# A change to a kernel

A Trainium2 kernel in Tile for eight cores. Each change is traced through the code before it is run; then its result is given, and at the end why.

## The inputs

From the reference program:

~~~python
kernel_name = 'mk_decoder_preln_d1_seqx_r4_27b6a4'
~~~

The reference program's inputs, by name, type and shape, before any split over the cores:

~~~text
x: bfloat16 [64, 128, 256]
ctx_1024: bfloat16 [64, 128, 256]
fside_Bx1xSxS2_0: bfloat16 [64, 1, 128, 128]
L0_attn_Wq: bfloat16 [256, 256]
L0_attn_bq: bfloat16 [256]
L0_attn_Wk: bfloat16 [256, 256]
L0_attn_bk: bfloat16 [256]
L0_attn_Wv: bfloat16 [256, 256]
L0_attn_bv: bfloat16 [256]
L0_attn_Wo: bfloat16 [256, 256]
L0_attn_bo: bfloat16 [256]
L0_xattn_Wq: bfloat16 [1024, 256]
L0_xattn_Wk: bfloat16 [1024, 256]
L0_xattn_Wv: bfloat16 [1024, 256]
L0_xattn_Wo: bfloat16 [256, 1024]
L0_ffn_w1: bfloat16 [1024, 256]
L0_ffn_b1: bfloat16 [1024]
L0_ffn_w2: bfloat16 [256, 1024]
L0_ffn_b2: bfloat16 [256]
~~~

## The kernel

This version passes the check below. Parts that the changes do not touch are left out, as marked.

~~~python
import numpy as np
from concourse import bass, mybir
from concourse.libnrt import PhysicalAddress
from concourse.replica_groups import get_dma_mask_from_physical, logical_to_physical_core_id
dt = mybir.dt
AF = mybir.ActivationFunctionType
ALU = mybir.AluOpType
AX = mybir.AxisListType
BF, F32, F16 = dt.bfloat16, dt.float32, dt.float16
B = 8
MAGIC = 1536.0
CORES = ("core_a", "core_b", "hbm")
def input_shard_spec():
    return {
        "x": (CORES, None, None),
        "ctx_1024": (CORES, None, None),
        "fside_Bx1xSxS2_0": (CORES, None, None, None),
    }
class View:
    def __init__(self, tile, arr, p0, p1, chain):
        self.tile, self.arr, self.p0, self.p1, self.chain = tile, arr, p0, p1, chain
    @property
    def shape(self):
        return (self.p1 - self.p0,) + self.arr.shape[1:]
    def __getitem__(self, idx):
        t = idx if isinstance(idx, tuple) else (idx,)
        a, b, _ = t[0].indices(self.p1 - self.p0)
        return View(self.tile, self.arr[(slice(None),) + t[1:]], self.p0 + a, self.p0 + b, self.chain + [("__getitem__", (idx,), {})])
    def rearrange(self, pattern, **sizes):
        lhs, rhs = [_groups(s) for s in pattern.split("->")]
        known = dict(sizes)
        for g, n in zip(lhs, self.arr.shape):
            rest = 1
            for x in g:
                rest *= known.get(x, 1)
            for x in g:
                if x not in known:
                    known[x] = n // rest
        shape = []
        for g in rhs:
            n = 1
            for x in g:
                n *= known[x]
            shape.append(n)
        return View(self.tile, self.arr.reshape(shape), self.p0, self.p1, self.chain + [("rearrange", (pattern,), sizes)])
    def unsqueeze(self, i):
        return View(self.tile, np.expand_dims(self.arr, i), self.p0, self.p1, self.chain + [("unsqueeze", (i,), {})])
    def to_broadcast(self, shape):
        return View(self.tile, np.broadcast_to(self.arr, (1,) + tuple(shape[1:])), self.p0, self.p1, self.chain + [("to_broadcast", (shape,), {})])
    def real(self):
        r = self.tile.get()
        for m, a, k in self.chain:
            r = getattr(r, m)(*a, **k)
        return r
    def region(self):
        u = np.unique(self.arr)
        return (self.p0, self.p1, int(u[0]), int(u[-1]), u)
# ... lines 58 to 70 left out
def _overlap(a, b):
    if a[0] >= b[1] or b[0] >= a[1] or a[2] > b[3] or b[2] > a[3]:
        return False
    if len(a[4]) == a[3] - a[2] + 1 and len(b[4]) == b[3] - b[2] + 1:
        return True
    return bool(np.intersect1d(a[4], b[4], assume_unique=True).size)
class Lazy:
    def __init__(self, make, shape, dtype, key=None, slots=0, psum=False):
        self.make, self.shape, self.dtype, self.key, self.slots, self.psum = make, list(shape), dtype, key, slots, psum
        self.obj = None
        self.acc = []
        self.left = 0
        self.done = 0
    def get(self):
        if self.obj is None:
            self.obj = self.make()
        return self.obj
    def full(self):
        n = 1
        for x in self.shape[1:]:
            n *= x
        return View(self, np.arange(n).reshape([1] + self.shape[1:]), 0, self.shape[0], [])
    def __getitem__(self, idx):
        return self.full()[idx]
class Pool_:
    def __init__(self, rec, pool, bufs, psum=False, lazy=True):
        self.rec, self.pool, self.bufs, self.psum, self.lazy = rec, pool, bufs, psum, lazy
    def tile(self, shape, dtype, name, tag=None, bufs=None):
        kw = {"name": name}
        if tag:
            kw["tag"] = tag
        if bufs:
            kw["bufs"] = bufs
        make = lambda: self.pool.tile(shape, dtype, **kw)
        if not self.lazy:
            t = Lazy(make, shape, dtype, psum=self.psum)
            t.get()
            return t
        return Lazy(make, shape, dtype, (id(self), tag or name), bufs or self.bufs, self.psum)
def _res(x):
    if isinstance(x, View):
        return x.real()
    if isinstance(x, Lazy):
        return x.get()
    return x
LAT = {"PE": 240.0, "ACT": 190.0, "DVE": 145.0, "POOL": 130.0, "DMA": 0.0}
PATIENCE = 300.0
class Recorder:
    def __init__(self):
        self.on = False
        self.ops = []
        self.prio = 0.0
        self.event = 0
    def engine(self, name, real):
        rec = self
        class E:
            def __getattr__(self, meth):
                def call(*a, **k):
                    if rec.on:
                        return rec.add(name, real, meth, a, k)
                    return getattr(real, meth)(*[_res(x) for x in a], **{q: _res(x) for q, x in k.items()})
                return call
        return E()
    def arrives(self, view, t):
        self.ops.append(dict(eng="DMA", calls=[], reads=[], writes=[view], dur=t, prio=-1e9, ev=-1))
    def add(self, eng, real, meth, a, k):
        writes, reads = [], []
        names = ["out"] if "out" in k else []
# ... lines 139 to 141 left out
        pos = list(a)
# ... lines 143 to 149 left out
        if eng == "PE" and last and last["eng"] == "PE" and last["ev"] == self.event and last["writes"][0].tile is writes[0].tile:
# ... lines 151 to 159 left out
        self.ops.append(dict(eng=eng, calls=[call], reads=reads, writes=writes, dur=dur, prio=self.prio, ev=self.event, mode=self.mode(k) if eng == "PE" else None))
    def either(self, *alts):
        if not self.on:
            return getattr(alts[0][1], alts[0][2])(**{q: _res(x) for q, x in alts[0][3].items()})
        o = None
        for eng, real, meth, k in alts:
            self.add(eng, real, meth, (), k)
            p = self.ops.pop()
            if o is None:
                o = dict(p, eng=None, alts={})
            o["alts"][eng] = (p["dur"], p["calls"])
        self.ops.append(o)
    @staticmethod
    def mode(k):
        l = k.get("lhsT")
        return l is not None and l.shape[0] == 64
# ... lines 176 to 181 left out
        ps = any(r.tile.psum for r in reads)
# ... lines 183 to 213 left out
    def schedule(self, free0, win):
        ops = self.ops
# ... lines 216 to 251 left out
        def offer(i):
            for e in ops[i].get("alts") or [ops[i]["eng"]]:
                avail[e].append(i)
# ... lines 255 to 279 left out
        while left:
            best = None
            for e in free:
# ... lines 283 to 301 left out
                m = min(c[0] for c in cand)
                c = min((c for c in cand if c[0] <= m + win.get(e, 0.0)), key=lambda c: (c[1], c[2]))
                if best is None or c[0] < best[0]:
                    best = c + (e,)
# ... lines 306 to 311 left out
            for t in otiles[i]:
                if id(t) not in held:
                    held.add(id(t))
                    fl = slots[t.key]
                    fl.remove(min(fl))
            free[e] = finish(i, s)
            left -= 1
        order = sorted((i for i in range(n) if ops[i]["calls"]), key=lambda i: (start[i], i))
        self.end = max(free.values())
        return order, start
    def emit(self, order):
        for i in order:
            for real, meth, a, k in self.ops[i]["calls"]:
                getattr(real, meth)(*[_res(x) for x in a], **{q: _res(x) for q, x in k.items()})
def kernel(tc, ins, outs):
    nc = tc.nc
    rec = Recorder()
    V, S, P, T = rec.engine("DVE", nc.vector), rec.engine("ACT", nc.scalar), rec.engine("POOL", nc.gpsimd), rec.engine("PE", nc.tensor)
    SY = rec.engine("SP", nc.sync)
    out = outs[0]
    pools = []
    def pool(name, bufs, space=None):
        cm = tc.tile_pool(name=name, bufs=bufs, **({"space": space} if space else {}))
        p = cm.__enter__()
        pools.append(cm)
        return p
    rconst = pool("const", 1)
    const = Pool_(rec, rconst, 1, lazy=False)
    wk = Pool_(rec, pool("wk", 3), 3)
    st = Pool_(rec, pool("st", 6), 6)
    big = Pool_(rec, pool("big", 2, bass.MemoryType.PSUM), 2, psum=True)
    sm = Pool_(rec, pool("sm", 4, bass.MemoryType.PSUM), 4, psum=True)
    mid_cm = tc.tile_pool(name="mid", bufs=1)
    mid = Pool_(rec, mid_cm.__enter__(), 1, lazy=False)
    def load(name, shape, ap, eng=SY, dtype=BF):
        t = (const if shape[0] == 1 or shape[1] * (shape[2] if len(shape) > 2 else 1) < 64 else mid).tile(shape, dtype, name=name)
        eng.dma_start(out=t[:], in_=ap)
        return t
    x_sb = mid.tile([128, B, 256], BF, name="x_sb")
    for lo, hi in ((0, 2), (2, 4), (4, 8)):
        SY.dma_start(out=x_sb[:, lo:hi, :], in_=ins["x"][lo:hi].rearrange("b q d -> q b d"))
    r2 = lambda n: ins[n].rearrange("(t p) f -> p t f", p=128)
    col = lambda n: ins[n].rearrange("(t p) -> p t", p=128)
    row = lambda n: ins[n].rearrange("(o f) -> o f", o=1)
    def load_t(name, shape, ap, pl=mid):
        t = pl.tile(shape, BF, name=name)
        SY.dma_start_transpose(out=t[:], in_=ap[:, :])
        return t
# ... lines 360 to 365 left out
    W = {}
# ... lines 367 to 373 left out
    W["oT"] = load_t("xWoT", [128, 8, 256], ins["L0_xattn_Wo"])
    w1T = load_t("w1T", [128, 2, 1024], ins["L0_ffn_w1"], const)
    w2T = load_t("w2T", [128, 8, 256], ins["L0_ffn_w2"], const)
    W["w1T"] = w1T
    b1 = load("b1", [128, 8], col("L0_ffn_b1"))
    b2 = load("b2", [1, 256], row("L0_ffn_b2"))
    S.preload_act_table_set("natural_log_exp_and_others")
    def make_ident(name, dtype):
        t = const.tile([128, 128], dtype, name=name)
        P.memset(t[:], 1.0)
        P.affine_select(out=t[:], in_=t[:], pattern=[[-1, 128]], compare_op=ALU.is_equal, fill=0.0, base=0, channel_multiplier=1)
        return t
    ident = make_ident("ident", BF)
    ident16 = make_ident("ident16", F16)
    ident32 = make_ident("ident32", F32)
    cmask = const.tile([128, 128], F32, name="cmask")
    P.memset(cmask[:], 0.0)
    P.affine_select(out=cmask[:], in_=cmask[:], pattern=[[-1, 128]], compare_op=ALU.is_ge, fill=-1e30, base=0, channel_multiplier=1)
    ones1 = const.tile([1, 128], BF, name="ones1")
    V.memset(ones1[:], 1.0)
    ones1f = const.tile([1, 128], F32, name="ones1f")
    V.memset(ones1f[:], 1.0)
    nc3 = const.tile([128, 3], F32, name="nc3")
    V.memset(nc3[:, 0:2], -1.0)
    V.memset(nc3[:, 2:3], -0.25)
    magic = const.tile([128, 1], F32, name="magic")
    V.memset(magic[:], MAGIC)
    mhalf = const.tile([128, 1], F32, name="mhalf")
    V.memset(mhalf[:], -0.5)
    eps = const.tile([128, 1], F32, name="eps")
    V.memset(eps[:], 1e-5)
    def xcopy(dst, src):
        rec.either(("ACT", nc.scalar, "copy", dict(out=dst, in_=src)), ("DVE", nc.vector, "tensor_copy", dict(out=dst, in_=src)))
    def transposes(dst, blocks, idn, dtype, evac):
        n = len(blocks)
        ps = sm.tile([128, 1024], dtype, name="tp", tag="sm")
        for i, blk in enumerate(blocks):
            T.transpose(ps[:, i * 128:(i + 1) * 128], blk, idn[:])
        src = ps[:, 0:n * 128]
        if len(dst.shape) == 3:
            src = src.rearrange("p (n f) -> p n f", n=n)
        xcopy(dst, src)
    def ln_stats(mv, src):
        s6 = st.tile([128, 6], F32, name="s6")
        V.bn_stats(out=s6[:], in_=src)
        V.bn_aggr(out=mv, in_=s6[:])
    def rstd(dst, var):
        S.activation(dst, var, AF.Ln, bias=eps[:, 0:1])
        S.activation(dst, dst, AF.Exp, scale=-0.5)
    def rstd_p(dst, var):
        P.tensor_scalar(out=dst, in0=var, scalar1=1e-5, scalar2=1.0, op0=ALU.add, op1=ALU.mult)
        P.tensor_tensor(out=dst, in0=dst, in1=mhalf[:, 0:1], op=ALU.pow)
    def nbias(dst, mean, rs, eng=P):
        if eng is V:
            V.scalar_tensor_tensor(out=dst, in0=mean, scalar=-1.0, in1=rs, op0=ALU.mult, op1=ALU.mult)
        else:
            P.tensor_scalar(out=dst, in0=mean, scalar1=rs, scalar2=-1.0, op0=ALU.mult, op1=ALU.mult)
    def ln_apply(dst, src, rs, nbv, eng=P):
        k = dict(out=dst, in0=src, scalar1=rs, scalar2=nbv, op0=ALU.mult, op1=ALU.add)
        if eng is None:
            rec.either(("POOL", nc.gpsimd, "tensor_scalar", k), ("DVE", nc.vector, "tensor_scalar", k))
        else:
            eng.tensor_scalar(**k)
    mv1 = const.tile([128, B, 2], F32, name="mv1")
    rs1 = const.tile([128, B], F32, name="rs1")
    nb1 = const.tile([128, B], F32, name="nb1")
    xn = mid.tile([128, B, 256], BF, name="xn")
    xnT = mid.tile([128, 2, B * 128], BF, name="xnT")
    def ln1(lo, hi):
        hs = slice(lo, hi)
        for b in range(lo, hi):
            ln_stats(mv1[:, b, :], x_sb[:, b, :])
        rstd(rs1[:, hs], mv1[:, hs, 1])
        nbias(nb1[:, hs], mv1[:, hs, 0], rs1[:, hs], V)
        for b in range(lo, hi):
            ln_apply(xn[:, b, :], x_sb[:, b, :], rs1[:, b:b + 1], nb1[:, b:b + 1], V if b < 2 else None)
    def ln1_t(lo, hi):
        n = hi - lo
        ps = sm.tile([128, 2, n * 128], BF, name="tp", tag="sm")
        for k in range(2):
            for i in range(n):
                T.transpose(ps[:, k, i * 128:(i + 1) * 128], xn[:, lo + i, k * 128:(k + 1) * 128], ident[:])
        xcopy(xnT[:, :, lo * 128:hi * 128], ps[:])
    G = mid.tile([128, 2, 256], BF, name="G")
    Wvo = mid.tile([128, 2, 256], BF, name="Wvo")
    u_sb = const.tile([128, 2], F32, name="u_sb")
    v_sb = const.tile([128, 2], BF, name="v_sb")
    c_sb = const.tile([1, 1], BF, name="c_sb")
    bvo = const.tile([1, 256], BF, name="bvo")
    bvo_b = mid.tile([128, 256], F32, name="bvo_b")
    b2_b = const.tile([128, 256], F32, name="b2_b")
    xb = mid.tile([128, B, 256], F32, name="xb")
    def fold(dst, lt, rt):
        ps = sm.tile([128, 512], F32, name="gp", tag="sm")
        for m in range(2):
            for j in range(2):
                T.matmul(ps[:, m * 256:(m + 1) * 256], lhsT=lt[:, j, m * 128:(m + 1) * 128], rhs=rt[:, j, :], start=(j == 0), stop=(j == 1))
        xcopy(dst[:].rearrange("p a b -> p (a b)"), ps[:])
    def fold_qk():
        fold(G, WqT, WkT)
        ps = sm.tile([128, 512], F32, name="up", tag="sm")
        for m in range(2):
            for j in range(2):
# ... lines 477 to 482 left out
        S.copy(out=u_sb[:], in_=ps[:, 0:2])
        S.copy(out=v_sb[:], in_=ps[:, 2:4])
        S.copy(out=c_sb[:], in_=ps[0:1, 4:5])
    def fold_vo():
        fold(Wvo, WvT, Wo)
        ps = sm.tile([128, 512], F32, name="up", tag="sm")
        for j in range(2):
            T.matmul(ps[0:1, 256:512], lhsT=bv[:, j:j + 1], rhs=Wo[:, j, :], start=(j == 0), stop=(j == 1))
        V.tensor_tensor(out=bvo[:], in0=ps[0:1, 256:512], in1=bo[:], op=ALU.add)
        bps = sm.tile([128, 512], F32, name="bvo_ps", tag="sm")
        T.matmul(bps[:, 0:256], lhsT=ones1[:], rhs=bvo[:], start=True, stop=True)
        S.copy(out=bvo_b[:], in_=bps[:, 0:256])
    def mk_b2():
        bps = sm.tile([128, 512], F32, name="b2_ps", tag="sm")
        T.matmul(bps[:, 0:256], lhsT=ones1[:], rhs=b2[:], start=True, stop=True)
        xcopy(b2_b[:], bps[:, 0:256])
    def mk_xb(b):
        P.tensor_tensor(out=xb[:, b, :], in0=x_sb[:, b, :], in1=bvo_b[:], op=ALU.add)
    rr = const.tile([128, B], F32, name="rr")
    TT = mid.tile([128, 2, B * 128], BF, name="TT")
    Vp = mid.tile([128, B, 256], BF, name="Vp")
    def proj(lo, hi):
        n = (hi - lo) * 128
        for m in range(2):
            ps = sm.tile([128, 512], F32, name="Tp", tag="sm")
            for j in range(2):
                T.matmul(ps[:, 0:n], lhsT=G[:, j, m * 128:(m + 1) * 128], rhs=xnT[:, j, lo * 128:hi * 128], start=(j == 0), stop=(j == 1))
            rec.either(("ACT", nc.scalar, "activation", dict(out=TT[:, m, lo * 128:hi * 128], in_=ps[:, 0:n], func=AF.Identity, bias=u_sb[:, m:m + 1])),
                       ("DVE", nc.vector, "tensor_scalar", dict(out=TT[:, m, lo * 128:hi * 128], in0=ps[:, 0:n], scalar1=u_sb[:, m:m + 1], scalar2=None, op0=ALU.add)))
        rrp = sm.tile([128, 512], F32, name="rrp", tag="sm")
        for i in range(hi - lo):
            b = lo + i
            for j in range(2):
                T.matmul(rrp[:, i:i + 1], lhsT=xnT[:, j, b * 128:(b + 1) * 128], rhs=v_sb[:, j:j + 1], start=(j == 0), stop=False)
            T.matmul(rrp[:, i:i + 1], lhsT=ones1[:], rhs=c_sb[:], start=False, stop=True)
        S.activation(rr[:, lo:hi], rrp[:, 0:hi - lo], AF.Copy, scale=1.0 / 16.0)
    def projv(b2):
        ps = sm.tile([128, 512], F32, name="Vpp", tag="sm")
        for bb in range(2):
            b = b2 * 2 + bb
            for j in range(2):
                T.matmul(ps[:, bb * 256:(bb + 1) * 256], lhsT=xnT[:, j, b * 128:(b + 1) * 128], rhs=Wvo[:, j, :], start=(j == 0), stop=(j == 1))
        xcopy(Vp[:, b2 * 2:b2 * 2 + 2, :].rearrange("p a b -> p (a b)"), ps[:])
    Vx = mid.tile([128, B, 16, 65], BF, name="Vx")
    P.memset(Vx[:, :, :, 64:65], 1.0)
    kTs, qTs, x2Ts = {}, {}, {}
    def kpart(b, h):
        if h == 0:
            kTs[b] = wk.tile([128, 8, 128], BF, name="kT", bufs=6)
        ps = sm.tile([128, 512], F32, name="kp", tag="sm")
        for e in range(4):
            ee = 4 * h + e
            for j in range(2):
                T.matmul(ps[:, e * 128:(e + 1) * 128], lhsT=W["kT"][:, j, ee * 128:(ee + 1) * 128], rhs=ctxT[:, j, b * 128:(b + 1) * 128], start=(j == 0), stop=(j == 1))
        xcopy(kTs[b][:, 4 * h:4 * h + 4, :].rearrange("p a b -> p (a b)"), ps[:])
    def vpart(b, h):
        ps = sm.tile([128, 512], F32, name="vp", tag="sm")
        for j in range(2):
            T.matmul(ps[:], lhsT=ctxT[:, j, b * 128:(b + 1) * 128], rhs=W["vT"][:, j, h * 512:(h + 1) * 512], start=(j == 0), stop=(j == 1))
        xcopy(Vx[:, b, 8 * h:8 * h + 8, 0:64], ps[:].rearrange("p (h d) -> p h d", h=8))
    def qpart(b, h):
        if h == 0:
            qTs[b] = wk.tile([128, 8, 128], BF, name="qT")
        ps = sm.tile([128, 512], F32, name="qp", tag="sm")
        for e in range(4):
            ee = 4 * h + e
            for j in range(2):
                T.matmul(ps[:, e * 128:(e + 1) * 128], lhsT=W["qT"][:, j, ee * 128:(ee + 1) * 128], rhs=x2Ts[b][:, j, :], start=(j == 0), stop=(j == 1))
        xcopy(qTs[b][:, 4 * h:4 * h + 4, :].rearrange("p a b -> p (a b)"), ps[:])
    x1 = mid.tile([128, B, 256], F32, name="x1")
    x2 = const.tile([128, B, 256], F32, name="x2")
    xn3T = const.tile([128, 2, B * 128], F16, name="xn3T")
    amax = const.tile([128, B], F32, name="amax")
    def self_steps(b):
        bs = slice(b * 128, (b + 1) * 128)
        ps = sm.tile([128, 512], F32, name="rawp", tag="sm")
        for j in range(2):
            T.matmul(ps[:, 0:128], lhsT=TT[:, j, bs], rhs=xnT[:, j, bs], start=(j == 0), stop=(j == 1))
        raw = wk.tile([128, 128], F32, name="raw", bufs=6)
        rec.either(("ACT", nc.scalar, "activation", dict(out=raw[:], in_=ps[:, 0:128], func=AF.Identity, bias=rr[:, b:b + 1], scale=1.0 / 16.0)),
                   ("DVE", nc.vector, "tensor_scalar", dict(out=raw[:], in0=ps[:, 0:128], scalar1=1.0 / 16.0, scalar2=rr[:, b:b + 1], op0=ALU.mult, op1=ALU.add)))
        yield
        nm = st.tile([128, 3], F32, name="nm")
        wsc = wk.tile([128, 128], F32, name="wsc")
        V.tensor_tensor_reduce(out=wsc[:], in0=raw[:], in1=cmask[:], op0=ALU.add, op1=ALU.max, scale=1.0, scalar=-1e30, accum_out=nm[:, 0:1])
        c64 = wk.tile([128, 64], F32, name="c64")
        crs = wk.tile([128, 32], F32, name="crs")
        r4 = raw[:].rearrange("p (a c) -> p a c", c=4)
        c2 = c64[:].rearrange("p (a c) -> p a c", c=2)
        P.tensor_tensor(out=c2, in0=r4[:, :, 0:2], in1=r4[:, :, 2:4], op=ALU.add)
        P.tensor_tensor(out=crs[:], in0=c2[:, :, 0], in1=c2[:, :, 1], op=ALU.add)
        yield
        m8 = wk.tile([128, 64], F32, name="m8")
        work = wk.tile([128, 128], F32, name="work")
        cur = raw
        for it in range(8):
            V.max(out=m8[:, it * 8:(it + 1) * 8], in_=cur[:])
            if it < 7:
                V.match_replace(out=work[:], in_to_replace=m8[:, it * 8:(it + 1) * 8], in_values=cur[:], imm_value=-1e30)
                cur = work
            yield
        V.tensor_reduce(out=nm[:, 2:3], in_=crs[:], axis=AX.X, op=ALU.max)
        P.tensor_scalar(out=nm[:, 1:2], in0=m8[:, 0:1], scalar1=0.0, scalar2=1.0, op0=ALU.max, op1=ALU.mult)
        sp = wk.tile([128, 128], F32, name="sp")
        V.scalar_tensor_tensor(out=sp[:], in0=raw[:], scalar=m8[:, 63:64], in1=raw[:], op0=ALU.is_ge, op1=ALU.mult)
        nb = st.tile([128, 3], F32, name="nb")
        P.tensor_tensor(out=nb[:], in0=nm[:], in1=nc3[:], op=ALU.mult)
        yield
        z = st.tile([128, 3], F32, name="z")
        pw = wk.tile([128, 128], BF, name="pw")
        psx = wk.tile([128, 128], BF, name="psx")
        pc = wk.tile([128, 32], BF, name="pc")
        S.activation(pw[:], wsc[:], AF.Exp, bias=nb[:, 0:1], accum_out=z[:, 0:1])
        S.activation(psx[:], sp[:], AF.Exp, bias=nb[:, 1:2], accum_out=z[:, 1:2])
        S.activation(pc[:], crs[:], AF.Exp, bias=nb[:, 2:3], scale=0.25, accum_out=z[:, 2:3])
        yield
        rz = st.tile([128, 3], F32, name="rz")
        V.reciprocal(out=rz[:], in_=z[:])
        A = wk.tile([128, 128], BF, name="A")
        A1 = wk.tile([128, 128], F32, name="A1")
        A2 = wk.tile([128, 128], F32, name="A2")
        A3 = wk.tile([128, 128], F32, name="A3")
        P.tensor_scalar(out=A1[:], in0=pw[:], scalar1=rz[:, 0:1], scalar2=1.0 / 3.0, op0=ALU.mult, op1=ALU.mult)
        P.tensor_scalar(out=A2[:], in0=psx[:], scalar1=rz[:, 1:2], scalar2=1.0 / 3.0, op0=ALU.mult, op1=ALU.mult)
        P.tensor_scalar(out=A3[:].rearrange("p (a c) -> p a c", c=4), in0=pc[:].unsqueeze(2).to_broadcast([128, 32, 4]), scalar1=rz[:, 2:3], scalar2=1.0 / 12.0,
                        op0=ALU.mult, op1=ALU.mult)
        P.tensor_tensor(out=A1[:], in0=A1[:], in1=A2[:], op=ALU.add)
        P.tensor_tensor(out=A[:], in0=A1[:], in1=A3[:], op=ALU.add)
        yield
        AT = wk.tile([128, 128], BF, name="AT")
        transposes(AT[:], [A[:]], ident, BF, S)
        yield
        po = sm.tile([128, 512], F32, name="avp", tag="sm")
        T.matmul(po[:, 0:256], lhsT=AT[:], rhs=Vp[:, b, :], start=True, stop=True)
        V.tensor_tensor(out=x1[:, b, :], in0=po[:, 0:256], in1=xb[:, b, :], op=ALU.add)
        yield
        mv = st.tile([128, 2], F32, name="l2mv")
        ln_stats(mv[:], x1[:, b, :])
        yield
        rs = st.tile([128, 1], F32, name="l2rs")
        rstd_p(rs[:], mv[:, 1:2])
        yield
        nbv = st.tile([128, 1], F32, name="l2nb")
        nbias(nbv[:], mv[:, 0:1], rs[:])
        xo = wk.tile([128, 256], BF, name="l2xo")
        ln_apply(xo[:], x1[:, b, :], rs[:, 0:1], nbv[:, 0:1], None)
        yield
        x2Ts[b] = wk.tile([128, 2, 128], BF, name="x2T")
        transposes(x2Ts[b][:], [xo[:, k * 128:(k + 1) * 128] for k in range(2)], ident, BF, S)
    NSELF = 20
    Sp, NM, PX, PT, CN = {}, {}, {}, {}, {}
    def s_part(y):
        b, g = y // 2, y % 2
        sp_ = Sp[y] = big.tile([128, 2, 4, 128], F32, name="sps", tag="big")
        for par in range(2):
            T.matmul(sp_[:, par], lhsT=ident[:], rhs=mask_sb[:, b, :].unsqueeze(1).to_broadcast([128, 4, 128]), start=True, stop=False, skip_group_check=True)
        for j in range(4):
            for par in range(2):
                pr = slice(par * 64, par * 64 + 64)
                T.matmul(sp_[:, par, j, :], lhsT=qTs[b][pr, 4 * g + j, :], rhs=kTs[b][pr, 4 * g + j, :], start=False, stop=False, skip_group_check=True)
        NM[y] = st.tile([128, 8], BF, name="negm")
        V.tensor_reduce(out=NM[y][:], in_=sp_[:].rearrange("p a j k -> p (a j) k"), axis=AX.X, op=ALU.max, negate=True)
    def e_part(y):
        sp_ = Sp.pop(y)
        for par in range(2):
            T.matmul(sp_[:, par], lhsT=ident[:], rhs=NM[y][:, 4 * par:4 * par + 4].unsqueeze(2).to_broadcast([128, 4, 128]), start=False, stop=True, skip_group_check=True)
        PX[y] = wk.tile([128, 2, 4, 128], BF, name="px", bufs=2)
        S.activation(PX[y][:], sp_[:], AF.Exp)
    def t_part(y):
        PT[y] = wk.tile([128, 2, 4, 128], BF, name="pt")
        px = PX.pop(y)
        transposes(PT[y][:].rearrange("p a j k -> p (a j) k"), [px[:, i // 4, i % 4, :] for i in range(8)], ident, BF, S)
    def pv(y):
        b, g = y // 2, y % 2
        if g == 0:
            CN[b] = wk.tile([128, 16, 64], BF, name="cn")
        for q in range(2):
            op = sm.tile([128, 512], F32, name="ops", tag="sm")
            for i in range(4):
                hh = 4 * q + i
                par, j = hh % 2, hh // 2
                T.matmul(op[:, i * 65:i * 65 + 65], lhsT=PT[y][:, par, j, :], rhs=Vx[:, b, 8 * g + hh, :], start=True, stop=True)
            ov = op[:, 0:260].rearrange("p (h d) -> p h d", d=65)
            rz = st.tile([128, 4], F32, name="rzx")
            V.reciprocal(out=rz[:], in_=ov[:, :, 64])
            V.tensor_tensor(out=CN[b][:, 8 * g + 4 * q:8 * g + 4 * q + 4, :], in0=ov[:, :, 0:64],
                            in1=rz[:].unsqueeze(2).to_broadcast([128, 4, 64]), op=ALU.mult)
    WP = {}
    def out_half(b, g):
        cT = wk.tile([128, 4, 128], BF, name="cTh")
        cnf = CN[b][:].rearrange("p h d -> p (h d)")
        transposes(cT[:], [cnf[:, (4 * g + e) * 128:(4 * g + e + 1) * 128] for e in range(4)], ident, BF, S)
        if g == 0:
            WP[b] = sm.tile([128, 512], F32, name="wop", tag="sm")
        for e in range(4):
            T.matmul(WP[b][:, 0:256], lhsT=cT[:, e, :], rhs=W["oT"][:, 4 * g + e, :], start=(g == 0 and e == 0), stop=(g == 1 and e == 3))
        if g == 1:
            V.tensor_tensor(out=x2[:, b, :], in0=WP[b][:, 0:256], in1=x1[:, b, :], op=ALU.add)
    def out_steps(b):
        bs = slice(b * 128, (b + 1) * 128)
        if b < B - 1:
            cT = wk.tile([128, 8, 128], BF, name="cT")
            cnf = CN[b][:].rearrange("p h d -> p (h d)")
            transposes(cT[:], [cnf[:, e * 128:(e + 1) * 128] for e in range(8)], ident, BF, S)
        yield
        if b < B - 1:
            po = sm.tile([128, 512], F32, name="wop", tag="sm")
            for e in range(8):
                T.matmul(po[:, 0:256], lhsT=cT[:, e, :], rhs=W["oT"][:, e, :], start=(e == 0), stop=(e == 7))
            V.tensor_tensor(out=x2[:, b, :], in0=po[:, 0:256], in1=x1[:, b, :], op=ALU.add)
        yield
        mv = st.tile([128, 2], F32, name="l3mv")
        ln_stats(mv[:], x2[:, b, :])
        rs = st.tile([128, 1], F32, name="l3rs")
        (rstd if b >= B - 2 else rstd_p)(rs[:], mv[:, 1:2])
        yield
        nbv = st.tile([128, 1], F32, name="l3nb")
        nbias(nbv[:], mv[:, 0:1], rs[:], V if b >= B - 2 else P)
        xo = wk.tile([128, 256], F16, name="l3xo")
        ln_apply(xo[:], x2[:, b, :], rs[:, 0:1], nbv[:, 0:1], V if b >= B - 2 else None)
        yield
        V.tensor_reduce(out=amax[:, b:b + 1], in_=xo[:], axis=AX.X, op=ALU.max, apply_absolute_value=True)
        transposes(xn3T[:, :, bs], [xo[:, k * 128:(k + 1) * 128] for k in range(2)], ident16, F16, S)
    def part_max(dst, src):
        ps = sm.tile([128, 512], F32, name="pmx", tag="sm")
        T.transpose(ps[0:1, 0:128], src, ident32[:])
        t1 = st.tile([1, 1], F32, name="t1")
        V.tensor_reduce(out=t1[:], in_=ps[0:1, 0:128], axis=AX.X, op=ALU.max)
        return t1
    def bcast(dst, src, op=None, const_=0.0, mul=1.0):
        ps = sm.tile([128, 512], F32, name="bcp", tag="sm")
        T.matmul(ps[:, 0:1], lhsT=ones1f[:], rhs=src, start=True, stop=True)
        V.tensor_scalar(out=dst, in0=ps[:, 0:1], scalar1=const_, scalar2=mul, op0=ALU.max, op1=ALU.mult)
    wsc_ = const.tile([128, 2], F32, name="wsc_")
    winv = const.tile([128, 2], F32, name="winv")
    wm = const.tile([128, 2], F32, name="wm")
    wmx = const.tile([128, 2, 4], F32, name="wmx")
    def wmax(i):
        f = (w1T, w2T)[i][:].rearrange("p a b -> p (a b)")
        for c in range(4):
            V.tensor_reduce(out=wmx[:, i, c:c + 1], in_=f[:, c * 512:(c + 1) * 512], axis=AX.X, op=ALU.max, apply_absolute_value=True)
    def quant_w():
        V.tensor_reduce(out=wm[:], in_=wmx[:], axis=AX.X, op=ALU.max)
        for i in range(2):
            t1 = part_max(None, wm[:, i:i + 1])
            bcast(wsc_[:, i:i + 1], t1[:], const_=1e-6, mul=1.0 / 127.0)
        V.reciprocal(out=winv[:], in_=wsc_[:])
        for i, w in enumerate((w1T, w2T)):
            tq = wk.tile([128, 2048], F16, name="tq", bufs=2)
            for c in range(4):
                f = lambda t: t[:].rearrange("p a b -> p (a b)")[:, c * 512:(c + 1) * 512]
                P.tensor_scalar(out=tq[:, c * 512:(c + 1) * 512], in0=f(w), scalar1=winv[:, i:i + 1], scalar2=MAGIC, op0=ALU.mult, op1=ALU.add)
                P.tensor_scalar(out=f(w), in0=tq[:, c * 512:(c + 1) * 512], scalar1=-MAGIC, scalar2=1.0, op0=ALU.add, op1=ALU.mult)
    gx_mine, gh_mine = (const.tile([1, 16], F32, name=n) for n in ("gx_mine", "gh_mine"))
    gx_all, gh_all = (const.tile([1, 8, 16], F32, name=n) for n in ("gx_all", "gh_all"))
    ev = []
    def at(t, fn, *a):
        ev.append((t, len(ev), fn, a))
# ... lines 741 to 751 left out
        at(-6.1 + b * 0.8, mk_xb, b)
    at(-6.0, projv, 0)
    at(-5.9, ln1, 2, 4)
    at(-5.8, ln1_t, 2, 4)
    at(-5.7, proj, 2, 4)
    at(-3.5, projv, 1)
    at(-4.0, ln1, 4, 8)
    at(-3.0, ln1_t, 4, 8)
    at(-2.6, proj, 4, 8)
    at(-2.0, projv, 2)
    at(-1.5, projv, 3)
    at(9.5, quant_w)
    at(9.6, mk_b2)
    def clear_exchange():
        for t, n in ((gx_all, 128), (gh_all, 128), (gx_mine, 16), (gh_mine, 16)):
            v = t[:] if n == 16 else t[:].rearrange("p a b -> p (a b)")
            P.tensor_scalar(out=v, in0=amax[0:1, 4:5].to_broadcast([1, n]), scalar1=0.0, scalar2=0.0, op0=ALU.max, op1=ALU.min)
    at(16.0, clear_exchange)
    for g in range(2):
        at(2 * (B - 1) + g + 1.5, out_half, B - 1, g)
    for b in range(B):
        g = self_steps(b)
        s0 = 2 * b - 8.4 if b else -7.5
        for i in range(NSELF):
            at(s0 + i * (0.32 if b else 0.25), next, g, None)
        for h in range(2):
            at(2 * b - 4 + h * 0.5, kpart, b, h)
            at(2 * b - 3 + h * 0.5, vpart, b, h)
            at(2 * b - 1.6 + h * 0.1, qpart, b, h)
        g = out_steps(b)
        late = 2.5 if 3 <= b < B - 1 else 0.0
        for i, t in enumerate((3.5, 4.1, 4.5, 4.9, 5.3)):
            at(2 * b + t + late, next, g, None)
# ... lines 785 to 787 left out
        at(y + 0.6, t_part, y)
        at(y + 1.4, pv, y)
    for view, t in ((x_sb[:, 0:2, :], 3400.0), (x_sb[:, 2:4, :], 3800.0), (x_sb[:, 4:8, :], 4600.0), (WqT[:], 5200.0), (WkT[:], 5800.0), (bq[:], 6000.0), (bk[:], 6100.0),
                    (WvT[:], 6700.0), (Wo[:], 7000.0), (ctxT[:], 9300.0), (W["kT"][:], 11600.0), (bv[:], 11800.0), (bo[:], 11900.0), (W["vT"][:], 14100.0), (W["qT"][:], 16400.0),
                    (mask_sb[:], 17900.0), (W["oT"][:], 20200.0), (w1T[:], 22500.0), (w2T[:], 24800.0), (b1[:], 25000.0), (b2[:], 25100.0)):
        rec.arrives(view, t)
    rec.on = True
    for t, _, fn, a in sorted(ev, key=lambda e: e[:2]):
        rec.prio, rec.event = t, rec.event + 1
        fn(*a)
    rec.on = False
    order, when = rec.schedule({"PE": 3000.0, "ACT": 2000.0, "DVE": 1000.0, "POOL": 5500.0}, {"PE": 100.0})
    print("SCHED", rec.end)
    E_ = mybir.EngineType
    with tc.manual_schedule(engines={E_.PE, E_.Activation, E_.DVE, E_.Pool}):
        rec.emit(order)
    mid_cm.__exit__(None, None, None)
    ffn_cm = tc.tile_pool(name="ffn", bufs=1, reuse_waits="tile")
    ffn = ffn_cm.__enter__()
    GR = [list(range(8))]
    def keep_warm(n):
        ps = sm.tile([128, 512], F32, name="idle", tag="sm")
        for _ in range(n):
            T.matmul(ps[:], lhsT=ident[:], rhs=W["w1T"][:, 0, 0:512], start=True, stop=True)
    def gmax(local, name, warm):
        ps = sm.tile([128, 512], F32, name="pmx", tag="sm")
        T.transpose(ps[0:1, 0:128], local, ident32[:])
        mine, every = {"gx": (gx_mine, gx_all), "gh": (gh_mine, gh_all)}[name]
        mine, every = mine.get(), every.get()
        V.tensor_reduce(out=mine[:, 0:1], in_=ps[0:1, 0:128], axis=AX.X, op=ALU.max)
        with tc.collective(replica_groups=GR, shared_outs=[every[:]], sems=1) as cc:
            (recv,) = cc.sems
            inc = cc.remote_dma_broadcast_einops(every[:], mine[:], remote_sem=recv, repeat="R p f -> S p R f")
            cc.wait_inc(recv, inc, acquire=[every[:]])
        keep_warm(warm[0])
        t2 = const.tile([1, 1], F32, name=name + "t2")
        V.tensor_reduce(out=t2[:], in_=every[:, :, 0], axis=AX.X, op=ALU.max)
        s = const.tile([128, 1], F32, name=name + "s")
        bcast(s[:], t2[:], const_=1e-6, mul=1.0 / 127.0)
        keep_warm(warm[1])
        inv = const.tile([128, 1], F32, name=name + "inv")
        V.reciprocal(out=inv[:], in_=s[:])
        return s, inv
    with tc.manual_schedule(engines={E_.PE}):
        am = const.tile([128, 1], F32, name="am")
        V.tensor_reduce(out=am[:], in_=amax[:], axis=AX.X, op=ALU.max)
        sx, sxi = gmax(am[:, 0:1], "gx", (1, 3))
        sc1 = const.tile([128, 1], F32, name="sc1")
        V.tensor_tensor(out=sc1[:], in0=sx[:], in1=wsc_[:, 0:1], op=ALU.mult)
        b1s = const.tile([128, 8], F32, name="b1s")
        V.tensor_scalar(out=b1s[:], in0=b1[:], scalar1=sc1[:, 0:1], scalar2=None, op0=ALU.mult)
        xq = ffn.tile([128, 2, B * 128], BF, name="xq")
        for n in range(2):
            tq = ffn.tile([128, 2, 512], F16, name="tqx", bufs=2)
            V.tensor_scalar(out=tq[:], in0=xn3T[:, :, n * 512:(n + 1) * 512], scalar1=sxi[:, 0:1], scalar2=MAGIC, op0=ALU.mult, op1=ALU.add)
            V.tensor_scalar(out=xq[:, :, n * 512:(n + 1) * 512], in0=tq[:], scalar1=MAGIC, scalar2=None, op0=ALU.subtract)
        hT = ffn.tile([128, 8, B * 128], F16, name="hT")
        hmax = const.tile([128, 9], F32, name="hmax")
        for e in range(8):
            ps = big.tile([128, 1024], F32, name="hp", tag="big")
            for n in range(2):
                for j in range(2):
                    T.matmul(ps[:, n * 512:(n + 1) * 512], lhsT=W["w1T"][:, j, e * 128:(e + 1) * 128], rhs=xq[:, j, n * 512:(n + 1) * 512], start=(j == 0), stop=(j == 1))
            parts = [slice(0, 1024)] if e < 7 else [slice(0, 512), slice(512, 1024)]
            for i, q in enumerate(parts):
                S.activation(hT[:, e, q], ps[:, q], AF.Gelu, bias=b1s[:, e:e + 1], scale=sc1[:, 0:1])
                V.tensor_reduce(out=hmax[:, e + i:e + i + 1], in_=hT[:, e, q], axis=AX.X, op=ALU.max, apply_absolute_value=True)
        keep_warm(9)
        hm = const.tile([128, 1], F32, name="hm")
        V.tensor_reduce(out=hm[:], in_=hmax[:], axis=AX.X, op=ALU.max)
        sh, shi = gmax(hm[:, 0:1], "gh", (5, 5))
        sc2 = const.tile([128, 1], F32, name="sc2")
        V.tensor_tensor(out=sc2[:], in0=sh[:], in1=wsc_[:, 1:2], op=ALU.mult)
        yo = ffn.tile([128, B, 256], BF, name="yo")
        P.tensor_scalar(out=b2_b[:], in0=b2_b[:], scalar1=sc2[:, 0:1], scalar2=1.0, op0=ALU.mult, op1=ALU.mult)
        for b in range(3, B):
            P.tensor_tensor(out=x2[:, b, :], in0=x2[:, b, :], in1=b2_b[:], op=ALU.add)
        gat = ffn.tile([128, 8, B, 256], BF, name="gat")
        for b in range(B):
            cs = slice(b * 128, (b + 1) * 128)
            tq = ffn.tile([128, 8, 128], F16, name="tq2", bufs=3)
            hq = ffn.tile([128, 8, 128], BF, name="hq", bufs=3)
            if b == 2:
                for i in range(3):
                    V.tensor_tensor(out=x2[:, i, :], in0=x2[:, i, :], in1=b2_b[:], op=ALU.add)
            if b < 2:
                V.tensor_scalar(out=tq[:], in0=hT[:, :, cs], scalar1=shi[:, 0:1], scalar2=MAGIC, op0=ALU.mult, op1=ALU.add)
            else:
                S.activation(tq[:], hT[:, :, cs], AF.Identity, scale=shi[:, 0:1], bias=magic[:, 0:1])
            V.tensor_scalar(out=hq[:], in0=tq[:], scalar1=MAGIC, scalar2=None, op0=ALU.subtract)
            po = sm.tile([128, 512], F32, name="yp", tag="sm")
            for e in range(8):
                T.matmul(po[:, 0:256], lhsT=hq[:, e, :], rhs=w2T[:, e, :], start=(e == 0), stop=(e == 7))
            V.scalar_tensor_tensor(out=yo[:, b, :], in0=po[:, 0:256], scalar=sc2[:, 0:1], in1=x2[:, b, :], op0=ALU.mult, op1=ALU.add)
    with tc.collective(replica_groups=GR, shared_outs=[gat[:]], sems=B) as cc:
        for arm in tc.SwitchCoreId([E_.Pool, E_.SP, E_.Activation], n=128):
            rank = arm.logical % 8
            tgt_phys = logical_to_physical_core_id(arm.logical - rank, arm.node_id_4)
            pa = PhysicalAddress.from_phys(tgt_phys, node_id=arm.node_id_4)
            mask = get_dma_mask_from_physical(arm.pa.phys, tgt_phys)
            if rank == 0:
                cc.wait_entry_barrier(synchronizes=[gat[:]])
                tot = sum(bin(get_dma_mask_from_physical(logical_to_physical_core_id(arm.logical + r, arm.node_id_4), tgt_phys)).count("1") for r in range(1, 8))
                stores = []
                for b in range(B):
                    cc.wait_inc(cc.sems[b], tot, acquire=[gat[:, 1:8, b, :]])
                    stores.append(SY.dma_start(out=out.rearrange("(r b) q d -> b q r d", r=8)[b, :, 1:8, :], in_=gat[:, 1:8, b, :]))
                for lo in (0, 4):
                    S.dma_start(out=out[lo:lo + 4].rearrange("b q d -> q b d"), in_=yo[:, lo:lo + 4])
                for i, s1 in enumerate(stores):
                    for s0 in stores[:i]:
                        tc.declare_no_dep(s1.ins if hasattr(s1, "ins") else s1, s0.ins if hasattr(s0, "ins") else s0, reason="the stores write different rows of out")
            else:
                for b in range(B):
                    cc.remote_dma(gat[:, rank, b, :], yo[:, b, :], remote_sem=cc.sems[b], pid=pa.pnc, routing_id=pa.rid, dma_engine_mask=mask)
    ffn_cm.__exit__(None, None, None)
    for cm in reversed(pools):
        cm.__exit__(None, None, None)
~~~

## The check

Each version is built for the chip and then run in the instruction-level simulator with its race detector on. The run must end, and the outputs must be finite and agree with the reference within bounds. A version can fail by a data race, a semaphore race, a deadlock, NaN or inf, wrong values, a read of memory that it has not written, or a refusal by the build. The simulator fills memory that was never written with NaN and refuses most reads of bytes that still belong to an earlier tile. Tile gives a tile its slot at its first write; tiles of one tag take their slots in the order in which the code first writes them, while other ready work may be reordered; a deadlock over slots is found when the kernel is built.

## Change 1, to the kernel above

~~~diff
--- before.py
+++ after.py
@@ -461,7 +461,6 @@
     c_sb = const.tile([1, 1], BF, name="c_sb")
     bvo = const.tile([1, 256], BF, name="bvo")
     bvo_b = mid.tile([128, 256], F32, name="bvo_b")
-    b2_b = const.tile([128, 256], F32, name="b2_b")
     xb = mid.tile([128, B, 256], F32, name="xb")
     def fold(dst, lt, rt):
         ps = sm.tile([128, 512], F32, name="gp", tag="sm")
@@ -492,10 +491,6 @@
         bps = sm.tile([128, 512], F32, name="bvo_ps", tag="sm")
         T.matmul(bps[:, 0:256], lhsT=ones1[:], rhs=bvo[:], start=True, stop=True)
         S.copy(out=bvo_b[:], in_=bps[:, 0:256])
-    def mk_b2():
-        bps = sm.tile([128, 512], F32, name="b2_ps", tag="sm")
-        T.matmul(bps[:, 0:256], lhsT=ones1[:], rhs=b2[:], start=True, stop=True)
-        xcopy(b2_b[:], bps[:, 0:256])
     def mk_xb(b):
         P.tensor_tensor(out=xb[:, b, :], in0=x_sb[:, b, :], in1=bvo_b[:], op=ALU.add)
     rr = const.tile([128, B], F32, name="rr")
@@ -677,6 +672,9 @@
         for e in range(4):
             T.matmul(WP[b][:, 0:256], lhsT=cT[:, e, :], rhs=W["oT"][:, 4 * g + e, :], start=(g == 0 and e == 0), stop=(g == 1 and e == 3))
         if g == 1:
+            ps = sm.tile([128, 512], F32, name="idle", tag="sm")
+            for _ in range(6):
+                T.matmul(ps[:], lhsT=ident[:], rhs=cT[:].rearrange("p a b -> p (a b)"), start=True, stop=True)
             V.tensor_tensor(out=x2[:, b, :], in0=WP[b][:, 0:256], in1=x1[:, b, :], op=ALU.add)
     def out_steps(b):
         bs = slice(b * 128, (b + 1) * 128)
@@ -761,7 +759,6 @@
     at(-2.0, projv, 2)
     at(-1.5, projv, 3)
     at(9.5, quant_w)
-    at(9.6, mk_b2)
     def clear_exchange():
         for t, n in ((gx_all, 128), (gh_all, 128), (gx_mine, 16), (gh_mine, 16)):
             v = t[:] if n == 16 else t[:].rearrange("p a b -> p (a b)")
@@ -797,7 +794,6 @@
         fn(*a)
     rec.on = False
     order, when = rec.schedule({"PE": 3000.0, "ACT": 2000.0, "DVE": 1000.0, "POOL": 5500.0}, {"PE": 100.0})
-    print("SCHED", rec.end)
     E_ = mybir.EngineType
     with tc.manual_schedule(engines={E_.PE, E_.Activation, E_.DVE, E_.Pool}):
         rec.emit(order)
@@ -828,57 +824,77 @@
         inv = const.tile([128, 1], F32, name=name + "inv")
         V.reciprocal(out=inv[:], in_=s[:])
         return s, inv
-    with tc.manual_schedule(engines={E_.PE}):
+    with tc.manual_schedule(engines={E_.PE, E_.DVE}):
         am = const.tile([128, 1], F32, name="am")
         V.tensor_reduce(out=am[:], in_=amax[:], axis=AX.X, op=ALU.max)
-        sx, sxi = gmax(am[:, 0:1], "gx", (1, 3))
+        sx, sxi = gmax(am[:, 0:1], "gx", (3, 4))
+        xq = ffn.tile([128, 2, B * 128], BF, name="xq")
+        def quant_x(lo, hi):
+            tq = ffn.tile([128, 2, 512], F16, name="tqx", bufs=3)
+            V.tensor_scalar(out=tq[:, :, 0:hi - lo], in0=xn3T[:, :, lo:hi], scalar1=sxi[:, 0:1], scalar2=MAGIC, op0=ALU.mult, op1=ALU.add)
+            return lambda: V.tensor_scalar(out=xq[:, :, lo:hi], in0=tq[:, :, 0:hi - lo], scalar1=MAGIC, scalar2=None, op0=ALU.subtract)
         sc1 = const.tile([128, 1], F32, name="sc1")
+        b1s = const.tile([128, 8], F32, name="b1s")
+        qa = quant_x(0, 256)
         V.tensor_tensor(out=sc1[:], in0=sx[:], in1=wsc_[:, 0:1], op=ALU.mult)
-        b1s = const.tile([128, 8], F32, name="b1s")
+        qa()
+        qb = quant_x(256, 512)
         V.tensor_scalar(out=b1s[:], in0=b1[:], scalar1=sc1[:, 0:1], scalar2=None, op0=ALU.mult)
-        xq = ffn.tile([128, 2, B * 128], BF, name="xq")
-        for n in range(2):
-            tq = ffn.tile([128, 2, 512], F16, name="tqx", bufs=2)
-            V.tensor_scalar(out=tq[:], in0=xn3T[:, :, n * 512:(n + 1) * 512], scalar1=sxi[:, 0:1], scalar2=MAGIC, op0=ALU.mult, op1=ALU.add)
-            V.tensor_scalar(out=xq[:, :, n * 512:(n + 1) * 512], in0=tq[:], scalar1=MAGIC, scalar2=None, op0=ALU.subtract)
+        qb()
+        qc = quant_x(512, 1024)
+        qc()
         hT = ffn.tile([128, 8, B * 128], F16, name="hT")
-        hmax = const.tile([128, 9], F32, name="hmax")
+        habs = ffn.tile([128, 3, B * 128], F16, name="habs")
+        hmax = const.tile([128, 7], F32, name="hmax")
         for e in range(8):
             ps = big.tile([128, 1024], F32, name="hp", tag="big")
-            for n in range(2):
+            for lo, hi in ((0, 256), (256, 512), (512, 1024)) if e == 0 else ((0, 512), (512, 1024)):
                 for j in range(2):
-                    T.matmul(ps[:, n * 512:(n + 1) * 512], lhsT=W["w1T"][:, j, e * 128:(e + 1) * 128], rhs=xq[:, j, n * 512:(n + 1) * 512], start=(j == 0), stop=(j == 1))
-            parts = [slice(0, 1024)] if e < 7 else [slice(0, 512), slice(512, 1024)]
+                    T.matmul(ps[:, lo:hi], lhsT=W["w1T"][:, j, e * 128:(e + 1) * 128], rhs=xq[:, j, lo:hi], start=(j == 0), stop=(j == 1))
+            parts = [slice(0, 1024)] if 0 < e < 7 else [slice(0, 512), slice(512, 1024)]
             for i, q in enumerate(parts):
                 S.activation(hT[:, e, q], ps[:, q], AF.Gelu, bias=b1s[:, e:e + 1], scale=sc1[:, 0:1])
-                V.tensor_reduce(out=hmax[:, e + i:e + i + 1], in_=hT[:, e, q], axis=AX.X, op=ALU.max, apply_absolute_value=True)
+                if e > 2:
+                    V.tensor_reduce(out=hmax[:, e - 3 + i:e - 2 + i], in_=hT[:, e, q], axis=AX.X, op=ALU.max, apply_absolute_value=True)
+            if e < 3:
+                P.tensor_scalar(out=habs[:, e, :], in0=hT[:, e, :], scalar1=0.0, scalar2=1.0, op0=ALU.abs_max, op1=ALU.mult)
+            if e in (4, 5):
+                V.tensor_tensor(out=habs[:, 0, :], in0=habs[:, 0, :], in1=habs[:, e - 3, :], op=ALU.max)
+            if e == 6:
+                V.tensor_reduce(out=hmax[:, 6:7], in_=habs[:, 0, :], axis=AX.X, op=ALU.max)
         keep_warm(9)
         hm = const.tile([128, 1], F32, name="hm")
         V.tensor_reduce(out=hm[:], in_=hmax[:], axis=AX.X, op=ALU.max)
         sh, shi = gmax(hm[:, 0:1], "gh", (5, 5))
         sc2 = const.tile([128, 1], F32, name="sc2")
+        yo = ffn.tile([128, B, 256], BF, name="yo")
+        gat = ffn.tile([128, 8, B, 256], BF, name="gat")
+        tqs, hqs, pos = {}, {}, {}
+        def quant_h(b):
+            cs = slice(b * 128, (b + 1) * 128)
+            tq = ffn.tile([128, 8, 128], F16, name="tq2", bufs=4)
+            hq = hqs[b] = ffn.tile([128, 8, 128], BF, name="hq", bufs=4)
+            halves = (slice(0, 4), slice(4, 8)) if b == 0 else (slice(0, 8),)
+            for h in halves:
+                if b < 3:
+                    V.tensor_scalar(out=tq[:, h], in0=hT[:, h, cs], scalar1=shi[:, 0:1], scalar2=MAGIC, op0=ALU.mult, op1=ALU.add)
+                else:
+                    S.activation(tq[:, h], hT[:, h, cs], AF.Identity, scale=shi[:, 0:1], bias=magic[:, 0:1])
+            for h in halves:
+                V.tensor_scalar(out=hq[:, h], in0=tq[:, h], scalar1=MAGIC, scalar2=None, op0=ALU.subtract)
+        def mm(b):
+            pos[b] = sm.tile([128, 512], F32, name="yp", tag="sm")
+            T.matmul(pos[b][:, 0:256], lhsT=ones1[:], rhs=b2[:], start=True, stop=False)
+            for e in range(8):
+                T.matmul(pos[b][:, 0:256], lhsT=hqs[b][:, e, :], rhs=w2T[:, e, :], start=False, stop=(e == 7))
+        quant_h(0)
         V.tensor_tensor(out=sc2[:], in0=sh[:], in1=wsc_[:, 1:2], op=ALU.mult)
-        yo = ffn.tile([128, B, 256], BF, name="yo")
-        P.tensor_scalar(out=b2_b[:], in0=b2_b[:], scalar1=sc2[:, 0:1], scalar2=1.0, op0=ALU.mult, op1=ALU.mult)
-        for b in range(3, B):
-            P.tensor_tensor(out=x2[:, b, :], in0=x2[:, b, :], in1=b2_b[:], op=ALU.add)
-        gat = ffn.tile([128, 8, B, 256], BF, name="gat")
+        quant_h(1)
         for b in range(B):
-            cs = slice(b * 128, (b + 1) * 128)
-            tq = ffn.tile([128, 8, 128], F16, name="tq2", bufs=3)
-            hq = ffn.tile([128, 8, 128], BF, name="hq", bufs=3)
-            if b == 2:
-                for i in range(3):
-                    V.tensor_tensor(out=x2[:, i, :], in0=x2[:, i, :], in1=b2_b[:], op=ALU.add)
-            if b < 2:
-                V.tensor_scalar(out=tq[:], in0=hT[:, :, cs], scalar1=shi[:, 0:1], scalar2=MAGIC, op0=ALU.mult, op1=ALU.add)
-            else:
-                S.activation(tq[:], hT[:, :, cs], AF.Identity, scale=shi[:, 0:1], bias=magic[:, 0:1])
-            V.tensor_scalar(out=hq[:], in0=tq[:], scalar1=MAGIC, scalar2=None, op0=ALU.subtract)
-            po = sm.tile([128, 512], F32, name="yp", tag="sm")
-            for e in range(8):
-                T.matmul(po[:, 0:256], lhsT=hq[:, e, :], rhs=w2T[:, e, :], start=(e == 0), stop=(e == 7))
-            V.scalar_tensor_tensor(out=yo[:, b, :], in0=po[:, 0:256], scalar=sc2[:, 0:1], in1=x2[:, b, :], op0=ALU.mult, op1=ALU.add)
+            mm(b)
+            if b + 2 < B:
+                quant_h(b + 2)
+            V.scalar_tensor_tensor(out=yo[:, b, :], in0=pos[b][:, 0:256], scalar=sc2[:, 0:1], in1=x2[:, b, :], op0=ALU.mult, op1=ALU.add)
     with tc.collective(replica_groups=GR, shared_outs=[gat[:]], sems=B) as cc:
         for arm in tc.SwitchCoreId([E_.Pool, E_.SP, E_.Activation], n=128):
             rank = arm.logical % 8
~~~

### Trace

1. The diff in order.
 - `b2_b`, `mk_b2` and its event `at(9.6, mk_b2)` go, and with them one "sm" tile `b2_ps`.
 - `out_half` with `g == 1` gains an "sm" tile "idle" and six matmuls reading `ident` and `cT`.
 - The print goes.
 - The tail's manual schedule now covers PE and DVE; the warm counts for gx become (3, 4).
 - `quant_x` quantizes columns 0:256, 256:512 and 512:1024, with three `tqx` buffers.
 - `habs` [128,3,1024] F16 is new; `hmax` shrinks from 9 to 7 columns; part of the absolute maximum moves to Pool.
 - `quant_h` and `mm` replace the last loop; `tq2` and `hq` get 4 buffers; the bias becomes a matmul of `ones1` and `b2`.

2. Does the removed bias come back with the right scale? Before, `x2` gained `b2_b * sc2`, for b = 0 and 1 only after `yo` had read it, and `yo = po * sc2 + x2`, which for b ≥ 2 is (po + b2)·sc2 + x2. Now `mm` opens with `lhsT=ones1[:], rhs=b2[:], start=True, stop=False`: ones [1,128] against [1,256] puts b2 on all 128 rows. The eight following matmuls have `start=False`, so they add to columns 0:256. The final `scalar_tensor_tensor` multiplies by `sc2` and adds `x2`. The algebra is the same for b ≥ 2; for b = 0 and 1 the bias now enters `yo` too. Both operands are BF, `b2` is written by its `load`, and `ones1` by a memset. No later line names `b2_b`. The remaining `rec.arrives` entry for `b2` has `calls=[]` and needs no reader, as with `b1`, which is read only in the tail.

3. Can the new "idle" tile in `out_half` starve the four "sm" slots? It happens once, for b = 7. `WP[7]` holds one slot from g = 0 until the V add. In the g = 1 event `tp` is needed first, is evacuated by `xcopy`, and then idle is acquired. Idle needs only PE work to end. `add` merges consecutive PE calls of one event that write one tile, so the six can be one recorded op; its full body is partly left out. The scheduler does `fl.remove(min(fl))` before `free[e] = finish(i, s)`, so an op that both takes and last uses a tile acquires first. `finish` itself is left out. Emission follows the computed order, and the tile needs no reader: `keep_warm` tiles have the same form. The output is 512 fp32, one bank; `cT` [128,4,128] rearranges to [128,512]. `cT` is written by `transposes` before that, and `WP` sits in another tile and bank.

4. Does fixed DVE order in the tail cause a cycle? Every DVE instruction must find its producers earlier in the code.
 - gx: `am`, `mine`, `t2`, `bcast`, `inv`, each after its source.
 - Then `tq` a, `sc1`, `xq` a, `tq` b, `b1s`, `xq` b, `tq` c, `xq` c. `b1s` reads `sc1`, written earlier. Three `tqx` tiles fit three buffers, so none waits.
 - The matmuls of e = 0 follow all of these in code.
 Nothing there waits for a later instruction.

5. Column coverage of `xq`: 256 + 256 + 512 = 1024. Each `tq` piece writes and reads the same `0:hi - lo`. For e = 0 the matmuls use exactly these ranges. Ranges 0:256 and 256:512 share a bank, and `start` clears written bits over the whole bank, as the Trainium skill's PSUM page says. Does that damage the first range? The j loop finishes both matmuls of 0:256 before 256:512 opens, so nothing accumulates later on 0:256; only bits are cleared and the data stays. The two Gelu halves for e = 0 each read one full bank; Tile orders ACT against PE by bank.

6. `hmax` by hand. e = 3 writes column 0, e = 4 column 1, e = 5 column 2, e = 6 column 3; e = 7 has two parts and writes columns 4 and 5. The `e == 6` branch writes column 6. All seven are written before `hm` reads them. For e = 0 the parts are two, but `e > 2` is false, so no negative column arises.

7. `habs`: Pool writes rows 0, 1, 2 at e = 0, 1, 2, each with |h| through `abs_max` with 0.0, then times 1.0. At e = 4 DVE takes max of rows 0 and 1, at e = 5 max of 0 and 2; `e - 3` gives 1 and 2. At e = 6 row 0 is reduced. So e = 0..2 enter through column 6 and e = 3..7 through the others. Pool reads `hT` in SBUF, not PSUM, which GpSimd may not touch. F16 keeps a maximum exact. DVE reads Pool's output across engines, and Tile adds that wait. The Trainium skill does not say whether GpSimd carries `abs_max`; nothing printed refuses it, though it is the one new operation code.

8. `quant_h` and `mm`: b = 0, DVE writes both halves 0:4 and 4:8 of `tq`, then of `hq`, giving all eight rows. `sc2` follows, then `quant_h(1)`. In the loop at b = 0: `mm(0)`, `quant_h(2)`, `yo` 0. At b = 2: `mm(2)`, `quant_h(4)`, `yo` 2; hq(4) reuses hq(0), whose reader `mm(0)` is earlier on PE, and tq(4) reuses tq(0), read by an earlier DVE op. At b = 5 `quant_h(7)` reuses hq(3), read by `mm(3)`. b = 6 and 7 add none. `hqs[7]` exists before `mm(7)`.

9. "sm" slots there: yp(4) needs a slot of yp(0), released by `yo` 0, four trips earlier in DVE order. DVE waits at `yo` 0 for `mm(0)`, which needs hq(0). For b ≥ 3 ACT writes `tq`, and DVE's `hq` waits on ACT, which depends on `shi`, `hT` and `magic` and, from b = 4 on, on the earlier DVE op that read the reused `tq`. The crossing waits all point backwards.

10. Space: the tail pool grows by 2048 (`tqx`) + 6144 (`habs`) + 2048 (`tq2`) + 2048 (`hq`) = 12288 bytes, from 73728 to 86016. The closed `mid` pool listed about 83 KB in the same space. With roughly 74 KB of `wk` and 26 KB of constants, about 186 KB stands against the 208 KiB in the Trainium skill's SBUF page, well clear of the limit.

11. `gat` is made a little earlier by call, but its first write is still the collective, with `wait_entry_barrier(synchronizes=[gat[:]])` and unchanged counts. `yo` is fully written for b = 0..7 before the sends.

12. Weighing: no fault followed to the end. The riskiest new access is `habs` across Pool and DVE, closed by the rows traced in step 7 and Tile's dependency; residual doubt lies with the left-out scheduler and the `abs_max` operand. The forecast is a pass.

Verdict before the run: it passes the check (chance of passing: 86 in 100).

### Result

The version was refused by the build.

~~~text
AssertionError: tensor_scalar on nc.gpsimd: op0=abs_max and op1=mult must each be one of bypass, add, subtract, mult, max, min, is_equal, is_gt, is_ge, is_le, is_lt, the Pool engine's TENSOR_SCALAR op set (neuron-cc: NCC_IXCG966 "Instruction engine check failed (Pool)"; a bit-vector op pair is a Vector-engine-only form there, NCC_IBIR766). not_equal and the bit-vector ops run on nc.vector.tensor_scalar; divide, pow, mod and abs_max on neither engine's tensor_scalar
~~~

## Trying a fix

The build refuses a `tensor_scalar` on `nc.gpsimd` with `op0=abs_max` and `op1=mult`. The added line under `if e < 3:` is the only such call: `P` is `nc.gpsimd`, and it writes `habs[:, e, :]` with `ALU.abs_max`. The message lists Pool's allowed operations; `mult` is among them, `abs_max` is not, and neither engine's `tensor_scalar` takes it. Steps 7 and 12 only held it as a doubt. A repair can give |h| on Pool from listed operations, so that the work stays off DVE. Multiplying by -2 and taking the maximum with 0 gives -2h for negative h and 0 otherwise; adding h gives |h|. The kernel already adds tensors on Pool. No other printed `tensor_scalar` names a refused operation.

~~~diff
--- before.py
+++ after.py
@@ -858,5 +858,6 @@
                     V.tensor_reduce(out=hmax[:, e - 3 + i:e - 2 + i], in_=hT[:, e, q], axis=AX.X, op=ALU.max, apply_absolute_value=True)
             if e < 3:
-                P.tensor_scalar(out=habs[:, e, :], in0=hT[:, e, :], scalar1=0.0, scalar2=1.0, op0=ALU.abs_max, op1=ALU.mult)
+                P.tensor_scalar(out=habs[:, e, :], in0=hT[:, e, :], scalar1=-2.0, scalar2=0.0, op0=ALU.mult, op1=ALU.max)
+                P.tensor_tensor(out=habs[:, e, :], in0=habs[:, e, :], in1=hT[:, e, :], op=ALU.add)
             if e in (4, 5):
                 V.tensor_tensor(out=habs[:, 0, :], in0=habs[:, 0, :], in1=habs[:, e - 3, :], op=ALU.max)
~~~

Both operations of the new `tensor_scalar` are in the message's list, and the tensor add has the in-place form of `A1`. Negative Gelu outputs are small, so -2h fits F16 and the sum is exact. No tile or byte is added; Tile orders both Pool writes before DVE's reads. The build had already emitted the recorded part, but slot deadlocks and the race detector come later, so the fixed DVE order and the idle tile remain the doubts. Chance of passing: 86 in 100.

The patched version passed the check.

The run confirms that both Pool forms are accepted and that the patched version's values, order and space pass the check; it was not run on a chip. The patch cures the fault for the check: the refused operation is gone and `habs` still holds |h|. It undoes no part of the change and adds no ordering beyond the data's own. Its price is three more Pool instructions. No other printed place needs mending.

## Why change 1 failed

The deciding rule comes from the message alone: the builder tests both operations of a Pool `tensor_scalar` against that engine's own set, so being a member of `ALU` is not enough. Moving the same line to `V` would not have been legal either. Before the change the maximum of |h| came from `V.tensor_reduce` with `apply_absolute_value=True`, which needs no absolute value from an elementwise instruction.

On a chip. The build refuses this version, so no program exists and nothing reaches a chip.

The trace in hindsight. Step 7 is where it went wrong. It reached the right line, worked out its arithmetic, and wrote that nothing printed refuses `abs_max`, calling it "the one new operation code". An unresolved legality question was then passed over, and step 12 kept it only as residual doubt. What was assumed is that an operation in `AluOpType` is accepted by Pool's `tensor_scalar`.

The printed code offered a warning: every other printed `P.tensor_scalar` uses only add, mult, max or min, and every other absolute value is taken by `V.tensor_reduce` with `apply_absolute_value=True`. That pattern does not prove the rule, but it marks `abs_max` as unproven.

The space, slot and bank steps found no fault, and the patched version passes with those lines unchanged. Step 10's growth of 12288 bytes holds for it too, since `habs` stays.

To carry over. When a change moves elementwise work to Pool's `tensor_scalar`, check each of `op0` and `op1` against that engine's accepted operations before tracing data flow; `abs_max` is refused there and, by the message, on the Vector engine's form as well.
